# A change to a kernel

A Trainium2 kernel in raw Bass. Each change is traced through the code before it is run; then its result is given, and at the end why.

## The inputs

From the reference program:

~~~python
kernel_name = 'mk_rec_standalone_d1_rec_r8_2362e5'
_drawn_inputs = setup_inputs
def setup_inputs(seed: int=0):
    np.random.seed(seed)
    _w = jnp.asarray
    def _rec_inputs():
        import jax
        import jax.numpy as jnp
        _rk = jax.random.key(seed)
        r_x = 8.71811e-05 + 1.00005 * jax.random.normal(jax.random.fold_in(_rk, 1), (512, 39, 16), jnp.float32)
        return r_x
    r_x = _rec_inputs()
    def _L0_rec_setup():
        import jax, jax.numpy as jnp
        import numpy as np
        B, F, D = (1024, 39, 16)
        HIDDEN = [128, 128, 128]
        def _cin(x, Ws, bs):
            F0 = x.shape[1]
            h = x
            outs = []
            n = len(Ws)
            for i, (W, b) in enumerate(zip(Ws, bs)):
                L = W.shape[-1]
                Fk = h.shape[1]
                Wr = W.reshape(F0, Fk, L)
                z = jnp.einsum('bfd,bgd->bfgd', x, h)
                cur = jax.nn.relu(jnp.einsum('bfgd,fgl->bld', z, Wr) + b[None, :, None])
                if i != n - 1:
                    h = cur[:, :L // 2]
                    direct = cur[:, L // 2:]
                else:
                    direct = cur
                outs.append(direct)
            return jnp.concatenate(outs, axis=1).sum(-1)
        key = jax.random.key(seed)
        ks = jax.random.split(key, 8)
        x = jax.random.normal(ks[0], (B, F, D), dtype=jnp.float32)
        field_nums = [F]
        Ws, bs = ([], [])
        for i, L in enumerate(HIDDEN):
            fan_in = field_nums[0] * field_nums[-1]
            lim = np.sqrt(6.0 / fan_in)
            Ws.append(jax.random.uniform(ks[1 + i], (fan_in, L), jnp.float32, -lim, lim))
            bs.append(jnp.zeros((L,), jnp.float32))
            field_nums.append(L // 2)
        return {'x': x, 'W0': Ws[0], 'W1': Ws[1], 'W2': Ws[2], 'b0': bs[0], 'b1': bs[1], 'b2': bs[2]}
    _L0_rec_all = _L0_rec_setup()
    _L0_rec_in = {k: v for k, v in _L0_rec_all.items() if k in ('W0', 'W1', 'W2', 'b0', 'b1', 'b2')}
    del _L0_rec_all
    return {'r_x': r_x, 'L0_rec_W0': _L0_rec_in['W0'], 'L0_rec_W1': _L0_rec_in['W1'], 'L0_rec_W2': _L0_rec_in['W2'], 'L0_rec_b0': _L0_rec_in['b0'], 'L0_rec_b1': _L0_rec_in['b1'], 'L0_rec_b2': _L0_rec_in['b2']}
def setup_inputs(seed=0):
    import zlib
    import numpy as np
    out = dict(_drawn_inputs(seed))
    spreads = {'L0_rec_b0': (0.0, 0.1), 'L0_rec_b1': (0.0, 0.1), 'L0_rec_b2': (0.0, 0.1)}
    factors = {}
    for name, (base, spread) in spreads.items():
        noise = np.random.default_rng([zlib.crc32(name.encode()), seed]).standard_normal(out[name].shape)
        drawn = base * np.exp(spread * noise) if base else spread * noise
        out[name] = jnp.asarray(drawn.astype(out[name].dtype))
    for name, factor in factors.items():
        out[name] = (out[name] * factor).astype(out[name].dtype)
    return out
~~~

## The kernel

This version passes the check below.

~~~python
from contextlib import ExitStack
import concourse.bass as bass
from concourse import mybir
F32 = mybir.dt.float32
F32R = mybir.dt.float32r
ALU = mybir.AluOpType
ACT = mybir.ActivationFunctionType
P = 128
B = 512
D = 16
F = 39
L = 128
H = L // 2
GROUP = 2
XLOAD = 2
SPARE = F * (F + 1) // 2 - 6 * P
TILES = {0: 7, 1: 20, 2: 20}
RING = 8
LAG = {0: 5, 1: 7, 2: 7}
Q = P // 4
VV, PP, PN, V1 = (2, 0, 0), (0, 2, 0), (0, 1, 1), (1, 0, 0)
PS = PP
MIX = {0: [VV, PN, PP, V1],
       1: [VV, PN, PP, PN, VV, PN, PP, PN, PN, PS],
       2: [PP, PN, VV, PN, PP, PN, VV, PN, PN, PS]}
HALF = F // 2
TAIL = 6
ORDER = [*range(8), 9, 8]
STEPS = ([(1, g, 0) for g in ORDER] + [(2, g, -1) for g in ORDER[TAIL:]]
         + [(0, g, 1) for g in range(4)] + [(2, g, 0) for g in ORDER[:TAIL]])
STEP = {(layer, g): s for s, (layer, g, _) in enumerate(STEPS)}
A_LAST, B_LAST, C_LAST = STEP[1, ORDER[-1]], STEP[2, ORDER[-1]], STEP[0, 3]
STEADY = 1
assert len(STEPS) % RING == 0
def steps_of(i):
    if not isinstance(i, int):
        return list(range(len(STEPS)))
    return [s for s, (_, _, off) in enumerate(STEPS) if 0 <= i + off < D]
def tally(counts):
    total, at = 0, {}
    for i in range(-1, D + 1):
        for s in steps_of(i):
            total += counts(*MIX[STEPS[s][0]][STEPS[s][1]])
            at[i, s] = total
    each = sum(counts(*MIX[layer][g]) for layer, g, _ in STEPS)
    def after(i, s):
        if isinstance(i, int):
            return at[i, s]
        return (i - STEADY) * each + at[STEADY, s]
    return after
groups_over = tally(lambda v, p, n: 1)
vect_over = tally(lambda v, p, n: int(v > 0))
pool_over = tally(lambda v, p, n: int(p > 0))
rounded_over = tally(lambda v, p, n: int(v + p > 0))
def slot_of(i, s):
    return (groups_over(i if isinstance(i, int) else STEADY, s) - 1) % RING
def zh_at(slot):
    return slot // 2 * 3 + slot % 2 * 2
def tiles_of(layer, g):
    return min(GROUP, TILES[layer] - GROUP * g)
SPLIT, NATIVE = {}, {}
for _layer in (0, 1, 2):
    for _t in range(TILES[_layer]):
        _v, _p, _n = MIX[_layer][_t // GROUP]
        assert _v + _p + _n == tiles_of(_layer, _t // GROUP)
        assert _v + _p <= 2 - STEP[_layer, _t // GROUP] % 2
        _to = SPLIT if _t % GROUP < _v + _p else NATIVE
        _to[_layer, _t] = len(_to)
W2_STAGED = [6, 7, 8, 9, STEP[0, 0]]
W2_ROUNDED = [8, 9, STEP[0, 0], STEP[0, 1], STEP[0, 2]]
NATIVE_OF = {layer: [t for ly, t in NATIVE if ly == layer] for layer in MIX}
W_LOADS = 2
SPLIT_GROUPS = {layer: sum(v + p > 0 for v, p, _ in MIX[layer]) for layer in MIX}
W_PARTS = {layer: SPLIT_GROUPS[layer] + (layer > 0) for layer in MIX}
def pair_rows():
    owner = [p % Q if p < 3 * Q and p % Q < SPARE else None for p in range(P)]
    rest = [f for f in range(SPARE, F) for _ in range(3)]
    rest += range(SPARE, SPARE + sum(f is None for f in owner) - len(rest))
    rest = iter(sorted(rest))
    owner = [next(rest) if f is None else f for f in owner]
    wanted = [6 * owner.count(f) + (f < SPARE) - 1 for f in range(F)]
    has = [{(f + s) % F for s in range(1, F // 2 + 1)} for f in range(F)]
    for short in range(F):
        while len(has[short]) < wanted[short]:
            came, todo = {short: None}, [short]
            for v in todo:
                for u in range(F):
                    if u not in came and v in has[u]:
                        came[u] = v
                        todo.append(u)
            u = next(u for u in todo if len(has[u]) > wanted[u])
            while came[u] is not None:
                has[u].remove(came[u])
                has[came[u]].add(u)
                u = came[u]
    partner = [{} for _ in range(P)]
    for f in range(F):
        gs = [f, *sorted(has[f])]
        for p in (p for p in range(P) if owner[p] == f):
            for t in range(6):
                partner[p][t] = gs.pop()
        if f < SPARE:
            g = gs.pop()
            for k in range(3):
                partner[f + k * Q][6] = g
        assert not gs
    return owner, partner
def cin_kernel(nc, x3_rows, xr_rows, x_rows, w0a, w0b, w1, w1n, w2, w2n, b, ident_dram, out):
    with ExitStack() as ctx:
        def sb(name, shape, dt):
            return ctx.enter_context(nc.sbuf_tensor(name, shape, dt))
        def pb(name, shape):
            return ctx.enter_context(nc.psum_tensor(name, shape, F32))
        def sem(name):
            return ctx.enter_context(nc.semaphore(name))
        xb = [sb(f"xb{k}", [P, TILES[1], B], F32) for k in range(2)]
        xr = sb("xr", [P, TILES[0], B], F32)
        x3 = sb("x3", [P, B], F32)
        with nc.sbuf_tensor("z", [P, RING, GROUP, B], F32) as z:
            pass
        zl = sb("zl", [P, RING, GROUP, B], F32R)
        zh = sb("zh", [P, RING // 2 * 3, B], F32R)
        wh = sb("wh", [P, len(SPLIT), L], F32R)
        wl = sb("wl", [P, len(SPLIT), L], F32R)
        wn = sb("wn", [P, len(NATIVE), L], F32)
        direct01 = sb("direct01", [P, B], F32)
        direct2 = sb("direct2", [P, B], F32)
        sum01 = sb("sum01", [P, B], F32)
        sum2 = sb("sum2", [P, B], F32)
        bias = sb("bias", [P, 3], F32)
        ident = sb("ident", [P, P], F32)
        acc = {n: pb(f"acc{n}", [P, B]) for n in (0, 1, 2)}
        h = {1: pb("h_in1", [P, B]), 2: pb("h_in2", [P, B]), 0: pb("x3p", [P, B])}
        zv = pb("zv", [P, 2, B])
        stage = xb[1][:].rearrange("p t (a l) -> p (t a) l", l=L)
        stage_at = {0: 2 * TILES[0], 1: 3 * TILES[0], 2: B // L * (2 * TAIL)}
        assert stage_at[1] + TILES[1] <= stage_at[2] <= B // L * TILES[1] - TILES[2]
        x_in = [[sem(f"x_in{k}_{g}") for g in range(5)] for k in range(2)]
        xr_in = [sem(f"xr_in{g}") for g in range(2)]
        x3_in = sem("x3_in")
        x3_ready = sem("x3_ready")
        w0_in, w_in = sem("w0_in"), {1: sem("w1_in"), 2: sem("w2_in")}
        bias_in, ident_in = sem("bias_in"), sem("ident_in")
        w0_folded, w0_native = sem("w0_folded"), sem("w0_native")
        w_rounded, w_split = sem("w_rounded"), {n: sem(f"w{n}_split") for n in (0, 1, 2)}
        z_made = sem("z_made")
        zh_ready = sem("zh_ready")
        vect_split, pool_split = sem("vect_split"), sem("pool_split")
        group_used = sem("group_used")
        h_ready = {1: sem("h1_ready"), 2: sem("h2_ready")}
        acc_read = {n: sem(f"acc{n}_read") for n in (0, 1, 2)}
        added01, added2 = sem("added01"), sem("added2")
        turned, out_ready, out_done = sem("turned"), sem("out_ready"), sem("out_done")
        block = ctx.enter_context(nc.Block())
        @block.sync
        def _(sp):
            wide = XLOAD * GROUP
            x_loads = TILES[1] // wide
            def load_x(chunk, par, q):
                sp.dma_start(xb[par][:, wide * q:wide * (q + 1), :], x_rows[chunk, q, :, :, :]).then_inc(x_in[par][q], 16)
            def load_shifted(chunk, q):
                t0, t1 = wide * q, min(wide * (q + 1), TILES[0])
                sp.dma_start(xr[:, t0:t1, :], xr_rows[chunk, :, t0:t1, :]).then_inc(xr_in[q], 16)
            def load_x3(chunk):
                sp.dma_start(x3[:], x3_rows[chunk, :, :]).then_inc(x3_in, 16)
            def iteration(i, par):
                first, last = (i == 0, i == D - 2) if isinstance(i, int) else (False, False)
                if not last:
                    sp.wait_ge(x3_ready, i + 2)
                    load_x3(i + 2)
                for q in range(x_loads):
                    g = max(XLOAD * q, XLOAD * q + 1, key=ORDER.index)
                    if first:
                        split = 1 if g < TAIL else 2
                        sp.wait_ge(w_split[split], W_PARTS[split])
                    elif g < TAIL:
                        sp.wait_ge(z_made, groups_over(i - 1, STEP[2, g]))
                    else:
                        sp.wait_ge(z_made, groups_over(i, STEP[2, g]))
                    load_x(i + 1, 1 - par, q)
                if not last:
                    for q in range(2):
                        sp.wait_ge(z_made, groups_over(i, STEP[0, XLOAD * q + 1]))
                        load_shifted(i + 2, q)
            def load_weights(layer, w, w_native):
                at, n = NATIVE[layer, NATIVE_OF[layer][0]], len(NATIVE_OF[layer])
                assert [NATIVE[layer, t] for t in NATIVE_OF[layer]] == list(range(at, at + n))
                sp.dma_start(stage[:, stage_at[layer]:stage_at[layer] + TILES[layer], :], w).then_inc(w_in[layer], 16)
                sp.dma_start(wn[:, at:at + n, :], w_native).then_inc(w_in[layer], 16)
            load_x3(0)
            for q in range(2):
                load_shifted(0, q)
            load_weights(1, w1, w1n)
            sp.dma_start(bias[:], b).then_inc(bias_in, 16)
            for q in range(2):
                load_x(0, 0, q)
            sp.wait_ge(x3_ready, 1)
            load_x3(1)
            load_x(0, 0, 2)
            load_weights(2, w2, w2n)
            for q in range(3, x_loads):
                load_x(0, 0, q)
            for q in range(2):
                sp.wait_ge(z_made, groups_over(-1, STEP[0, XLOAD * q + 1]))
                load_shifted(1, q)
            sp.dma_start(ident[:], ident_dram).then_inc(ident_in, 16)
            iteration(0, 0)
            with sp.Fori(0, (D - 4) // 2) as pair:
                iteration(2 * pair + 1, 1)
                iteration(2 * pair + 2, 0)
            iteration(D - 3, 1)
            iteration(D - 2, 0)
            sp.wait_ge(out_ready, 2)
            sp.dma_start(out.rearrange("(k p) c -> p k c", p=P),
                         z[:, 0, 0:2, :].rearrange("p a (k c) -> p (a k) c", c=2 * L)).then_inc(out_done, 16)
            sp.wait_ge(out_done, 16)
        @block.vector
        def _(dve):
            def split_weights(layer, groups):
                for g in groups:
                    v, p, _ = MIX[layer][g]
                    if layer and g == HALF // GROUP:
                        at = SPLIT[layer, HALF]
                        dve.tensor_tensor(wh[H:P, at, :], stage[H:P, stage_at[layer] + HALF, :],
                                          wh[H:P, at, :].bitcast(F32), ALU.subtract).then_inc(w_split[layer], 1)
                        p = 1
                    if (layer, g) == (0, 3):
                        at = SPLIT[0, 6]
                        dve.tensor_tensor(wh[2 * Q:3 * Q, at, :], stage[2 * Q:3 * Q, stage_at[0] + 6, :],
                                          wh[2 * Q:3 * Q, at, :].bitcast(F32), ALU.subtract).then_inc(w_split[0], 1)
                    elif v + p:
                        at = SPLIT[layer, GROUP * g]
                        s0 = stage_at[layer] + GROUP * g
                        dve.tensor_tensor(wl[:, at:at + v + p, :], stage[:, s0:s0 + v + p, :],
                                          wh[:, at:at + v + p, :].bitcast(F32), ALU.subtract).then_inc(w_split[layer], 1)
            def make(i, s, par):
                layer, g, off = STEPS[s]
                v, _, _ = MIX[layer][g]
                rw, n, slot = P, tiles_of(layer, g), slot_of(i, s)
                over = groups_over(i, s)
                if layer == 0:
                    dve.wait_ge(xr_in[g // XLOAD], 16 * (i + 2))
                    if g == 0:
                        dve.wait_ge(x3_ready, i + 2)
                else:
                    nth = (i + off) // 2 if isinstance(i, int) else (i + off - (par + off) % 2) // 2
                    dve.wait_ge(x_in[(par + off) % 2][g // XLOAD], 16 * (nth + 1))
                    if g == 0:
                        dve.wait_ge(h_ready[layer], 2 * (i + 1))
                if v:
                    if not (isinstance(i, int) and vect_over(i, s) == 1):
                        dve.wait_ge(vect_split, vect_over(i, s) - 1)
                    to = zv[0:rw, 0:n, :]
                else:
                    if not (isinstance(i, int) and over <= RING):
                        dve.wait_ge(group_used, over - RING)
                    to = z[0:rw, slot, 0:n, :]
                t0 = GROUP * g
                xs = xr if layer == 0 else xb[(par + off) % 2]
                dve.tensor_tensor(to, xs[0:rw, t0:t0 + n, :], h[layer][0:rw, :].unsqueeze(1).to_broadcast([rw, n, B]),
                                  ALU.mult).then_inc(z_made, 1)
            def split(i, s):
                rw, slot = P, slot_of(i, s)
                dve.wait_ge(zh_ready, rounded_over(i, s))
                if s == C_LAST:
                    dve.tensor_tensor(zh[Q:2 * Q, zh_at(slot), :], zv[Q:2 * Q, 0, :],
                                      zh[Q:2 * Q, zh_at(slot), :].bitcast(F32), ALU.subtract).then_inc(vect_split, 1)
                    return
                dve.tensor_tensor(zl[0:rw, slot, :, :], zv[0:rw, :, :],
                                  zh[0:rw, zh_at(slot):zh_at(slot) + 2, :].bitcast(F32),
                                  ALU.subtract).then_inc(vect_split, 1)
            def iteration(i, par):
                waiting = None
                for s in steps_of(i):
                    if isinstance(i, int) and i == 0 and s in W2_ROUNDED:
                        two = W2_ROUNDED.index(s)
                        dve.wait_ge(w_rounded, SPLIT_GROUPS[0] + SPLIT_GROUPS[1] + 2 * two + 2)
                        split_weights(2, (2 * two, 2 * two + 1))
                    make(i, s, par)
                    if waiting is not None:
                        split(i, waiting)
                    layer, g, _ = STEPS[s]
                    waiting = s if MIX[layer][g][0] else None
                if waiting is not None:
                    split(i, waiting)
            dve.memset(sum01[:], 0.0).then_inc(added01, 1)
            dve.memset(sum2[:], 0.0).then_inc(added2, 1)
            dve.wait_ge(w0_in, 32)
            folded = stage_at[0]
            dve.tensor_tensor(stage[:, folded:folded + TILES[0], :], stage[:, 0:TILES[0], :],
                              stage[:, TILES[0]:2 * TILES[0], :], ALU.add).then_inc(w0_folded, 1)
            dve.wait_ge(w0_folded, 1)
            for (layer, t), at in NATIVE.items():
                if layer == 0:
                    dve.tensor_copy(wn[:, at, :], stage[:, folded + t, :]).then_inc(w0_native, 1)
            dve.wait_ge(w_rounded, SPLIT_GROUPS[0])
            split_weights(0, range(4))
            iteration(-1, 1)
            dve.wait_ge(w_rounded, SPLIT_GROUPS[0] + SPLIT_GROUPS[1])
            split_weights(1, range(10))
            iteration(0, 0)
            with dve.Fori(0, (D - 4) // 2) as pair:
                iteration(2 * pair + 1, 1)
                iteration(2 * pair + 2, 0)
            iteration(D - 3, 1)
            iteration(D - 2, 0)
            iteration(D - 1, 1)
            iteration(D, 0)
            dve.wait_ge(acc_read[2], D)
            dve.wait_ge(added2, D)
            dve.tensor_tensor(sum2[:], sum2[:], direct2[:], ALU.add).then_inc(added2, 1)
            dve.wait_ge(turned, 1)
            dve.tensor_copy(z[:, 0, 0:2, :].rearrange("p a (k c) -> p (a k) c", c=2 * L)[:, :, 0:L],
                            acc[1][:].rearrange("p (k c) -> p k c", c=L)).then_inc(out_ready, 1)
        @block.scalar
        def _(act):
            def round_weights(layer, groups):
                for g in groups:
                    v, p, _ = MIX[layer][g]
                    if v + p:
                        at = SPLIT[layer, GROUP * g]
                        s0 = stage_at[layer] + GROUP * g
                        act.activation(wh[:, at:at + v + p, :], stage[:, s0:s0 + v + p, :], ACT.Copy).then_inc(w_rounded, 1)
            def round_products(i, s):
                layer, g, _ = STEPS[s]
                v, p, _ = MIX[layer][g]
                rw, slot, k = P, slot_of(i, s), v + p
                if k == 0:
                    return
                if not (isinstance(i, int) and groups_over(i, s) <= RING):
                    act.wait_ge(group_used, groups_over(i, s) - RING)
                act.wait_ge(z_made, groups_over(i, s))
                src = zv[0:rw, 0:k, :] if v else z[0:rw, slot, 0:k, :]
                act.activation(zh[0:rw, zh_at(slot):zh_at(slot) + k, :], src, ACT.Copy).then_inc(zh_ready, 1)
            def relu_out(layer, i, h_free, group, direct):
                act.wait_ge(group_used, group)
                if layer == 1:
                    act.wait_ge(added01, i + 1)
                if h_free is not None:
                    act.wait_ge(z_made, h_free)
                for half in range(2):
                    act.activation(h[layer + 1][half * H:(half + 1) * H, :], acc[layer][0:H, :], ACT.Relu,
                                   bias=bias[0:H, layer:layer + 1]).then_inc(h_ready[layer + 1], 1)
                act.activation(direct, acc[layer][H:L, :], ACT.Relu,
                               bias=bias[H:L, layer:layer + 1]).then_inc(acc_read[layer], 1)
            def relu_last(i):
                act.wait_ge(group_used, groups_over(i, B_LAST))
                act.wait_ge(added2, i)
                act.activation(direct2[:], acc[2][:], ACT.Relu, bias=bias[:, 2:3]).then_inc(acc_read[2], 1)
            def copy_x3(i, g_done):
                act.wait_ge(x3_in, 16 * (i + 3))
                if g_done is not None:
                    act.wait_ge(z_made, g_done)
                act.activation(h[0][:], x3[:], ACT.Copy).then_inc(x3_ready, 1)
            def iteration(i):
                number = isinstance(i, int)
                for s in steps_of(i):
                    if number and i == 0 and s in W2_STAGED:
                        act.wait_ge(w_in[2], 16 * W_LOADS)
                        two = W2_STAGED.index(s)
                        round_weights(2, (2 * two, 2 * two + 1))
                    if s == A_LAST + LAG[1] or (number and i == D - 1 and s == STEP[2, 0]):
                        relu_out(1, i, None if number and i < 1 else groups_over(i, B_LAST),
                                 groups_over(i, A_LAST), direct01[H:L, :])
                    if s == B_LAST + LAG[2] and not (number and i < 1):
                        relu_last(i)
                    if s == C_LAST + LAG[0] and not (number and i > D - 2):
                        relu_out(0, i, groups_over(i, A_LAST), groups_over(i, C_LAST), direct01[0:H, :])
                    round_products(i, s)
                    if s == C_LAST and not (number and i >= D - 2):
                        copy_x3(i, groups_over(i, C_LAST))
            act.dma_start(stage[:, 0:TILES[0], :], w0a).then_inc(w0_in, 16)
            act.dma_start(stage[:, TILES[0]:2 * TILES[0], :], w0b).then_inc(w0_in, 16)
            act.wait_ge(x3_in, 16)
            act.activation(h[0][:], x3[:], ACT.Copy).then_inc(x3_ready, 1)
            act.wait_ge(w0_folded, 1)
            round_weights(0, range(4))
            for s in steps_of(-1):
                round_products(-1, s)
            act.wait_ge(w_in[1], 16 * W_LOADS)
            round_weights(1, range(10))
            act.wait_ge(bias_in, 16)
            act.wait_ge(added01, 1)
            relu_out(0, -1, None, groups_over(-1, C_LAST), sum01[0:H, :])
            copy_x3(-1, groups_over(-1, C_LAST))
            iteration(0)
            with act.Fori(0, (D - 4) // 2) as pair:
                iteration(2 * pair + 1)
                iteration(2 * pair + 2)
            iteration(D - 3)
            iteration(D - 2)
            iteration(D - 1)
            iteration(D)
            relu_last(D)
            act.wait_ge(turned, 2)
            act.activation(z[:, 0, 0:2, :].rearrange("p a (k c) -> p (a k) c", c=2 * L)[:, :, L:2 * L],
                           acc[2][:].rearrange("p (k c) -> p k c", c=L), ACT.Copy).then_inc(out_ready, 1)
        @block.gpsimd
        def _(pool):
            def split_products(i, s):
                layer, g, _ = STEPS[s]
                _, p, _ = MIX[layer][g]
                rw, slot = P, slot_of(i, s)
                if p == 0:
                    return
                pool.wait_ge(zh_ready, rounded_over(i, s))
                hi = zh[0:rw, zh_at(slot):zh_at(slot) + p, :]
                pool.tensor_tensor(zl[0:rw, slot, 0:p, :], z[0:rw, slot, 0:p, :], hi.bitcast(F32),
                                   ALU.subtract).then_inc(pool_split, 1)
            def add_last(i):
                pool.wait_ge(acc_read[2], i)
                pool.wait_ge(added2, i)
                pool.tensor_tensor(sum2[:], sum2[:], direct2[:], ALU.add).then_inc(added2, 1)
            def add_first(i):
                number = isinstance(i, int)
                lo = 0
                pool.wait_ge(acc_read[1], i + 1)
                if number and i == D - 1:
                    lo = H
                    pool.wait_ge(pool_split, pool_over(D, STEP[2, TAIL]))
                else:
                    pool.wait_ge(acc_read[0], i + 2)
                pool.wait_ge(added01, i + 1)
                pool.tensor_tensor(sum01[lo:L, :], sum01[lo:L, :], direct01[lo:L, :], ALU.add).then_inc(added01, 1)
            def iteration(i):
                number = isinstance(i, int)
                for s in steps_of(i):
                    split_products(i, s)
                    if s == 1 and not (number and i < 1):
                        add_first(i - 1)
                    if s == B_LAST + LAG[2] + 1 and not (number and i < 1):
                        add_last(i)
            for s in steps_of(-1):
                split_products(-1, s)
            pool.wait_ge(acc_read[0], 1)
            iteration(0)
            with pool.Fori(0, (D - 4) // 2) as pair:
                iteration(2 * pair + 1)
                iteration(2 * pair + 2)
            iteration(D - 3)
            iteration(D - 2)
            iteration(D - 1)
            for s in steps_of(D):
                split_products(D, s)
                if s == STEP[2, TAIL]:
                    add_first(D - 1)
                    pool.wait_ge(added01, D + 1)
        @block.tensor
        def _(pe):
            def group(i, s):
                layer, g, _ = STEPS[s]
                v, p, _ = MIX[layer][g]
                slot, n = slot_of(i, s), tiles_of(layer, g)
                number = isinstance(i, int)
                first, last = g == 0, s in (A_LAST, B_LAST, C_LAST)
                if first:
                    before_it = i + 1 if layer == 0 else i
                    if not (number and before_it < 1):
                        pe.wait_ge(acc_read[layer], before_it)
                    if number and i == (-1 if layer == 0 else 0):
                        pe.wait_ge(w_split[layer], W_PARTS[layer])
                        if layer == 0:
                            pe.wait_ge(w0_native, sum(ly == 0 for ly, _ in NATIVE))
                        else:
                            pe.wait_ge(w_in[layer], 16 * W_LOADS)
                def depth(t):
                    return P
                order = [*range(v + p, n), *range(v + p)]
                for k in order:
                    if k == v + p:
                        pe.wait_ge(z_made, groups_over(i, s))
                    elif k == 0 and v:
                        pe.wait_ge(vect_split, vect_over(i, s))
                    elif k == 0:
                        pe.wait_ge(pool_split, pool_over(i, s))
                    t = GROUP * g + k
                    d = depth(t)
                    if k >= v + p:
                        terms = [(wn[0:d, NATIVE[layer, t], :], z[0:d, slot, k, :])]
                    else:
                        at = SPLIT[layer, t]
                        hi, lo = zh[0:d, zh_at(slot) + k, :], zl[0:d, slot, k, :]
                        if (layer, t) == (0, 6):
                            terms = [(wh[:, at, :], zh[:, zh_at(slot) + k, :])]
                        elif layer and t == HALF:
                            terms = [(wh[:, at, :], hi), (wh[:, at, :], lo)]
                        else:
                            terms = [(wh[0:d, at, :], hi), (wl[0:d, at, :], hi), (wh[0:d, at, :], lo)]
                    for m, (w, zz) in enumerate(terms):
                        mm = pe.matmul(acc[layer][:], w, zz, start=first and k == order[0] and m == 0,
                                       stop=last and k == order[-1] and m == len(terms) - 1)
                mm.then_inc(group_used, 1)
            def iteration(i):
                for s in steps_of(i):
                    group(i, s)
            iteration(-1)
            iteration(0)
            with pe.Fori(0, (D - 4) // 2) as pair:
                iteration(2 * pair + 1)
                iteration(2 * pair + 2)
            iteration(D - 3)
            iteration(D - 2)
            iteration(D - 1)
            iteration(D)
            pe.wait_ge(ident_in, 16)
            for layer, total, added, count in ((1, sum01, added01, D + 1), (2, sum2, added2, D + 1)):
                pe.wait_ge(added, count)
                pe.wait_ge(acc_read[layer], D)
                for k in range(B // P):
                    mm = pe.transpose(acc[layer][:, k * L:(k + 1) * L], total[:, k * P:(k + 1) * P], ident[:])
                mm.then_inc(turned, 1)
def kernel(**inputs):
    import numpy as np
    import concourse.bacc as bacc
    from concourse.bass_utils import run_bass_kernel_spmd
    xd = np.ascontiguousarray(inputs["r_x"]).transpose(2, 1, 0)
    xr_rows = np.zeros((D, P, TILES[0], B), xd.dtype)
    x3_rows = np.zeros((D, P, B), xd.dtype)
    owner, partner = pair_rows()
    for p in range(P):
        x3_rows[:, p] = xd[:, owner[p]]
        for t, g in partner[p].items():
            xr_rows[:, p, t] = xd[:, g]
    wide = XLOAD * GROUP
    x_rows = np.stack([xd[:, 0:F:2], xd[:, [*range(1, F, 2), F - 1]]], axis=1)
    x_rows = x_rows.reshape(D, 2, TILES[1] // wide, wide, B).transpose(0, 2, 1, 3, 4)
    x_rows = np.repeat(x_rows, H, axis=2)
    w0 = np.ascontiguousarray(inputs["L0_rec_W0"])
    w0a = np.zeros((P, TILES[0], L), w0.dtype)
    w0b = np.zeros((P, TILES[0], L), w0.dtype)
    for p in range(P):
        for t, g in partner[p].items():
            w0a[p, t] = w0[owner[p] * F + g]
            if g != owner[p]:
                w0b[p, t] = w0[g * F + owner[p]]
    wt = {}
    for n in (1, 2):
        w = np.ascontiguousarray(inputs[f"L0_rec_W{n}"])
        w = np.concatenate([w, w[(F - 1) * H:]]).reshape(TILES[n], P, L).transpose(1, 0, 2)
        wt[f"w{n}"], wt[f"w{n}n"] = w, w[:, NATIVE_OF[n]]
    arrays = {"x3_rows": x3_rows, "xr_rows": xr_rows, "x_rows": x_rows, "w0a": w0a, "w0b": w0b, **wt,
              "b": np.stack([inputs[f"L0_rec_b{n}"] for n in range(3)], axis=1),
              "ident": np.eye(P, dtype=np.float32)}
    arrays = {f"in_{k}": np.ascontiguousarray(v) for k, v in arrays.items()}
    nc = bacc.Bacc("TRN2", target_bir_lowering=False, num_devices=1)
    args = [nc.dram_tensor(k, v.shape, mybir.dt.from_np(v.dtype), kind="ExternalInput").ap()
            for k, v in arrays.items()]
    args.append(nc.dram_tensor("out", (B, 2 * L), F32, kind="ExternalOutput").ap())
    cin_kernel(nc, *args)
    return run_bass_kernel_spmd(nc, [arrays], core_ids=[0]).results[0]["out"]
~~~

## The check

Each version is built for the chip and then run in the instruction-level simulator with its race detector on. The run must end, and the outputs must be finite and agree with the reference within bounds. A version can fail by a data race, a semaphore race, a deadlock, NaN or inf, wrong values, a read of memory that it has not written, or a refusal by the build. The simulator fills memory that was never written with NaN and refuses most reads of bytes that still belong to an earlier tile.

## Change 1, to the kernel above

~~~diff
--- before.py
+++ after.py
@@ -21,8 +21,8 @@
 VV, PP, PN, V1 = (2, 0, 0), (0, 2, 0), (0, 1, 1), (1, 0, 0)
 PS = PP
 MIX = {0: [VV, PN, PP, V1],
-       1: [VV, PN, PP, PN, VV, PN, PP, PN, PN, PS],
-       2: [PP, PN, VV, PN, PP, PN, VV, PN, PN, PS]}
+       1: [VV, PN, PP, PN, VV, PP, PP, PN, PN, PS],
+       2: [PP, PN, VV, PP, PP, PN, VV, PN, PN, PS]}
 HALF = F // 2
 TAIL = 6
 ORDER = [*range(8), 9, 8]
@@ -55,7 +55,7 @@
 def slot_of(i, s):
     return (groups_over(i if isinstance(i, int) else STEADY, s) - 1) % RING
 def zh_at(slot):
-    return slot // 2 * 3 + slot % 2 * 2
+    return slot * 2
 def tiles_of(layer, g):
     return min(GROUP, TILES[layer] - GROUP * g)
 SPLIT, NATIVE = {}, {}
@@ -63,7 +63,6 @@
     for _t in range(TILES[_layer]):
         _v, _p, _n = MIX[_layer][_t // GROUP]
         assert _v + _p + _n == tiles_of(_layer, _t // GROUP)
-        assert _v + _p <= 2 - STEP[_layer, _t // GROUP] % 2
         _to = SPLIT if _t % GROUP < _v + _p else NATIVE
         _to[_layer, _t] = len(_to)
 W2_STAGED = [6, 7, 8, 9, STEP[0, 0]]
@@ -119,14 +118,13 @@
         with nc.sbuf_tensor("z", [P, RING, GROUP, B], F32) as z:
             pass
         zl = sb("zl", [P, RING, GROUP, B], F32R)
-        zh = sb("zh", [P, RING // 2 * 3, B], F32R)
+        zh = sb("zh", [P, RING * 2, B], F32R)
         wh = sb("wh", [P, len(SPLIT), L], F32R)
         wl = sb("wl", [P, len(SPLIT), L], F32R)
         wn = sb("wn", [P, len(NATIVE), L], F32)
-        direct01 = sb("direct01", [P, B], F32)
-        direct2 = sb("direct2", [P, B], F32)
-        sum01 = sb("sum01", [P, B], F32)
-        sum2 = sb("sum2", [P, B], F32)
+        direct = sb("direct", [P, 2, B], F32)
+        sums = sb("sums", [P, 2, B], F32)
+        direct01, direct2, sum01, sum2 = direct[:, 0, :], direct[:, 1, :], sums[:, 0, :], sums[:, 1, :]
         bias = sb("bias", [P, 3], F32)
         ident = sb("ident", [P, P], F32)
         acc = {n: pb(f"acc{n}", [P, B]) for n in (0, 1, 2)}
@@ -149,7 +147,8 @@
         group_used = sem("group_used")
         h_ready = {1: sem("h1_ready"), 2: sem("h2_ready")}
         acc_read = {n: sem(f"acc{n}_read") for n in (0, 1, 2)}
-        added01, added2 = sem("added01"), sem("added2")
+        cleared, summed = sem("cleared"), sem("summed")
+        total01, total2 = sem("total01"), sem("total2")
         turned, out_ready, out_done = sem("turned"), sem("out_ready"), sem("out_done")
         block = ctx.enter_context(nc.Block())
         @block.sync
@@ -283,8 +282,8 @@
                     waiting = s if MIX[layer][g][0] else None
                 if waiting is not None:
                     split(i, waiting)
-            dve.memset(sum01[:], 0.0).then_inc(added01, 1)
-            dve.memset(sum2[:], 0.0).then_inc(added2, 1)
+            dve.memset(sums[:], 0.0).then_inc(cleared, 1)
+            dve.memset(direct2[:], 0.0).then_inc(cleared, 1)
             dve.wait_ge(w0_in, 32)
             folded = stage_at[0]
             dve.tensor_tensor(stage[:, folded:folded + TILES[0], :], stage[:, 0:TILES[0], :],
@@ -307,8 +306,8 @@
             iteration(D - 1, 1)
             iteration(D, 0)
             dve.wait_ge(acc_read[2], D)
-            dve.wait_ge(added2, D)
-            dve.tensor_tensor(sum2[:], sum2[:], direct2[:], ALU.add).then_inc(added2, 1)
+            dve.wait_ge(total2, 1)
+            dve.tensor_tensor(sum2[:], sum2[:], direct2[:], ALU.add).then_inc(total2, 1)
             dve.wait_ge(turned, 1)
             dve.tensor_copy(z[:, 0, 0:2, :].rearrange("p a (k c) -> p (a k) c", c=2 * L)[:, :, 0:L],
                             acc[1][:].rearrange("p (k c) -> p k c", c=L)).then_inc(out_ready, 1)
@@ -334,8 +333,8 @@
                 act.activation(zh[0:rw, zh_at(slot):zh_at(slot) + k, :], src, ACT.Copy).then_inc(zh_ready, 1)
             def relu_out(layer, i, h_free, group, direct):
                 act.wait_ge(group_used, group)
-                if layer == 1:
-                    act.wait_ge(added01, i + 1)
+                if layer == 1 and not (isinstance(i, int) and i < 1):
+                    act.wait_ge(summed, 16 * i)
                 if h_free is not None:
                     act.wait_ge(z_made, h_free)
                 for half in range(2):
@@ -345,7 +344,10 @@
                                bias=bias[H:L, layer:layer + 1]).then_inc(acc_read[layer], 1)
             def relu_last(i):
                 act.wait_ge(group_used, groups_over(i, B_LAST))
-                act.wait_ge(added2, i)
+                if isinstance(i, int) and i == D:
+                    act.wait_ge(total2, 1)
+                else:
+                    act.wait_ge(summed, 16 * i)
                 act.activation(direct2[:], acc[2][:], ACT.Relu, bias=bias[:, 2:3]).then_inc(acc_read[2], 1)
             def copy_x3(i, g_done):
                 act.wait_ge(x3_in, 16 * (i + 3))
@@ -380,7 +382,7 @@
             act.wait_ge(w_in[1], 16 * W_LOADS)
             round_weights(1, range(10))
             act.wait_ge(bias_in, 16)
-            act.wait_ge(added01, 1)
+            act.wait_ge(cleared, 2)
             relu_out(0, -1, None, groups_over(-1, C_LAST), sum01[0:H, :])
             copy_x3(-1, groups_over(-1, C_LAST))
             iteration(0)
@@ -407,34 +409,31 @@
                 hi = zh[0:rw, zh_at(slot):zh_at(slot) + p, :]
                 pool.tensor_tensor(zl[0:rw, slot, 0:p, :], z[0:rw, slot, 0:p, :], hi.bitcast(F32),
                                    ALU.subtract).then_inc(pool_split, 1)
-            def add_last(i):
-                pool.wait_ge(acc_read[2], i)
-                pool.wait_ge(added2, i)
-                pool.tensor_tensor(sum2[:], sum2[:], direct2[:], ALU.add).then_inc(added2, 1)
-            def add_first(i):
-                number = isinstance(i, int)
-                lo = 0
-                pool.wait_ge(acc_read[1], i + 1)
-                if number and i == D - 1:
-                    lo = H
-                    pool.wait_ge(pool_split, pool_over(D, STEP[2, TAIL]))
-                else:
-                    pool.wait_ge(acc_read[0], i + 2)
-                pool.wait_ge(added01, i + 1)
-                pool.tensor_tensor(sum01[lo:L, :], sum01[lo:L, :], direct01[lo:L, :], ALU.add).then_inc(added01, 1)
             def iteration(i):
                 number = isinstance(i, int)
                 for s in steps_of(i):
+                    due = s == 1 and not (number and i < 1)
+                    if due:
+                        pool.wait_ge(acc_read[0], i + 1)
+                        pool.wait_ge(acc_read[1], i)
+                        if not (number and i == 1):
+                            pool.wait_ge(acc_read[2], i - 1)
+                            pool.wait_ge(summed, 16 * (i - 1))
                     split_products(i, s)
-                    if s == 1 and not (number and i < 1):
-                        add_first(i - 1)
-                    if s == B_LAST + LAG[2] + 1 and not (number and i < 1):
-                        add_last(i)
+                    if due:
+                        pool.dma_start(sums[:], direct[:], accum_op=ALU.add).then_inc(summed, 16)
+                    if number and i == D - 1 and s == STEP[2, 5]:
+                        pool.wait_ge(acc_read[2], D - 1)
+                        pool.wait_ge(summed, 16 * (D - 1))
+                        pool.tensor_tensor(sum2[:], sum2[:], direct2[:], ALU.add).then_inc(total2, 1)
             for s in steps_of(-1):
                 split_products(-1, s)
+            pool.wait_ge(cleared, 2)
             pool.wait_ge(acc_read[0], 1)
             iteration(0)
-            with pool.Fori(0, (D - 4) // 2) as pair:
+            iteration(1)
+            iteration(2)
+            with pool.Fori(1, (D - 4) // 2) as pair:
                 iteration(2 * pair + 1)
                 iteration(2 * pair + 2)
             iteration(D - 3)
@@ -443,8 +442,11 @@
             for s in steps_of(D):
                 split_products(D, s)
                 if s == STEP[2, TAIL]:
-                    add_first(D - 1)
-                    pool.wait_ge(added01, D + 1)
+                    pool.wait_ge(acc_read[1], D)
+                    pool.wait_ge(pool_split, pool_over(D, STEP[2, TAIL]))
+                    pool.wait_ge(total2, 1)
+                    pool.tensor_tensor(sum01[H:L, :], sum01[H:L, :], direct01[H:L, :], ALU.add).then_inc(total01, 1)
+                    pool.wait_ge(total01, 1)
         @block.tensor
         def _(pe):
             def group(i, s):
@@ -503,7 +505,7 @@
             iteration(D - 1)
             iteration(D)
             pe.wait_ge(ident_in, 16)
-            for layer, total, added, count in ((1, sum01, added01, D + 1), (2, sum2, added2, D + 1)):
+            for layer, total, added, count in ((1, sum01, total01, 1), (2, sum2, total2, 2)):
                 pe.wait_ge(added, count)
                 pe.wait_ge(acc_read[layer], D)
                 for k in range(B // P):
@@ -542,7 +544,7 @@
               "b": np.stack([inputs[f"L0_rec_b{n}"] for n in range(3)], axis=1),
               "ident": np.eye(P, dtype=np.float32)}
     arrays = {f"in_{k}": np.ascontiguousarray(v) for k, v in arrays.items()}
-    nc = bacc.Bacc("TRN2", target_bir_lowering=False, num_devices=1)
+    nc = bacc.Bacc("TRN2", target_bir_lowering=False, num_devices=1, dynamic_dma_scratch_size=4096)
     args = [nc.dram_tensor(k, v.shape, mybir.dt.from_np(v.dtype), kind="ExternalInput").ap()
             for k, v in arrays.items()]
     args.append(nc.dram_tensor("out", (B, 2 * L), F32, kind="ExternalOutput").ap())
~~~

### Trace

1. The diff, hunk by hunk.
 - `MIX`: layer 1 group 5 and layer 2 group 3 go from PN to PP.
 - `zh_at` becomes `slot * 2`; one assert goes; `zh` grows from 12 to 16 rows.
 - `direct01`/`direct2` and `sum01`/`sum2` become views of `direct` and `sums`, each [128, 2, 512].
 - Semaphores `added01`, `added2` give way to `cleared`, `summed`, `total01`, `total2`.
 - Vector: the memsets cover `sums` and `direct2`; the last add uses `total2`.
 - Scalar: `relu_out`, `relu_last` and the prologue change their waits.
 - Pool: `add_last` and `add_first` go, replaced by one accumulating DMA per iteration, two final adds, and iterations 1 and 2 peeled before `Fori(1, 6)`.
 - Tensor: the final waits become `total01` 1 and `total2` 2.
 - Build: `dynamic_dma_scratch_size=4096`.

2. Space, in bytes per partition. SPLIT holds 6+16+16 = 38 tiles and NATIVE 1+4+4 = 9. `xb` 81920, `xr` 14336, `x3` 2048, `z`/`zl` sharing 32768, `zh` 32768, `wh`+`wl`+`wn` 85 × 512 = 43520, `direct` 4096, `sums` 4096, `ident` 512, `bias` 12. The sum is 216076. The Trainium skill's SBUF page gives 224 KiB active less a 16 KiB descriptor scratch, which is 212992 and would be too little. With a scratch of 4096 the room is about 225,000, leaving about 9,000. It fits. The DMA needs few descriptors: 128 rows of 4096 contiguous bytes.

3. Does the new MIX upset a count? Every group still has v+p > 0, so SPLIT_GROUPS stays 4, 10, 10 and W_PARTS 4, 11, 11. `pool_over` counts p > 0, true of PN and PP alike. NATIVE_OF[1] = [3, 7, 15, 17] and NATIVE_OF[2] = [3, 11, 15, 17], minus what PN places: layer 2 has PN at groups 1, 5, 7, 8, so tiles 3, 11, 15, 17. The indices are consecutive, so the assert in `load_weights` holds, and the host slices `w[:, NATIVE_OF[n]]` with the same lists. The DMA shapes agree.

4. Do the new PP groups read something unready? For them `order` is [0, 1]; k = 0 waits for `pool_split`, whose instruction waited for `zh_ready`. Pool writes `zl[slot, 0:2]` over `z[slot, 0:2]`, after the scalar engine read it. `wl` for both tiles comes from `split_weights` with v+p = 2. All operands are written.

5. Do `zh` rows collide? Slot 7 uses rows 14 and 15 of 16, each slot owning two rows. Reuse is gated by `act.wait_ge(group_used, groups_over(i, s) - RING)`. The removed assert served the 3-row packing of odd slots, which no longer exists.

6. What must be written before the first DMA, at i = 1, step 1? It reads all of `direct`. Rows 0:64 of `direct01` come from relu_out(0, 0), making `acc_read[0]` 2; the wait is i+1 = 2. Rows 64:128 come from relu_out(1, 0), `acc_read[1]` 1; the wait is 1. `direct2` is zero from the memset, `cleared` 2, on which Pool waits. `sums` is cleared, then `sum01[0:H]` is written by relu_out(0, -1), after the scalar wait for `cleared` 2. No unwritten byte is read.

7. Are the sums complete? Layer 0 has chunk 0 written directly and DMAs 1..15 adding relu_out(0, 0..14), chunks 1..15. Layer 1: the DMAs add relu_out(1, 0..14), and Pool's last add takes relu_out(1, 15). Layer 2: DMA 1 adds zeros, DMAs 2..15 add relu_last(1..14), Pool adds relu_last(15) at step 23 of iteration 15, vector adds relu_last(16). Each is added once.

8. Can a direct buffer be overwritten while DMA i reads it? relu_out(1, i), at step 16, waits `summed` 16·i. relu_last(i), at step 20, waits the same. relu_out(0, i), at step 22, has no such wait for `direct01[0:H]`. Is that a race? The scalar queue has already passed the wait at step 16 of the same iteration, so DMA i has finished reading. For i = 0 no DMA exists. For i = 15 layer 1's relu comes at step 18 and waits 240. Closed by that preceding wait.

9. Do two accumulating DMAs overlap? DMA i waits `summed` 16·(i-1), except i = 1 with none before it. The Trainium skill's DMA page warns that an accumulate loses a write landing between its read and its write, and that only the full increment means landed. In a middle trip, i = 6: wait 80, after five DMAs. One is in flight. Intermediate counts cannot satisfy a wait early: DMA i+1 needs `acc_read[0]` i+2, incremented at scalar step 22, after both scalar waits for 16·i. No other increment can meet those waits.

10. Is there a cycle? Pool now waits before split_products(i, 1). The latest of its needs is relu_out(0, i-1), scalar step 22 of iteration i-1. That needs `group_used` through step 17 and roundings of steps 18 to 21, whose slots were freed eight groups earlier. Pool has already done every split of iteration i-1. The scalar wait at step 16 needs DMA i, issued after the rounding of step 1, long past. No cycle.

11. Loop bounds: Pool runs 0, 1, 2, then pairs 1..5 for i = 3..12, then 13, 14, 15. The other engines run pairs 0..5 for i = 1..12. The same range is covered, and `slot_of` for integer i = 1, 2 gives s mod 8 as the symbolic form does, since 24 groups per iteration divide by 8.

12. The tail. Pool waits `acc_read[2]` 15 and `summed` 240, adds, and `total2` becomes 1. relu_last(16) waits `total2` 1 before overwriting `direct2`. Vector waits `acc_read[2]` 16 and `total2` 1, then makes it 2; it cannot supply the first increment. Pool adds `sum01[H:L]` after `acc_read[1]` 16 and makes `total01` 1. The tensor engine reads all 128 rows of `sum01` after `total01` 1. Are rows 0:64 covered? The Pool instruction follows its wait for `summed` 240, so yes.

13. Legality: the accumulating DMA is issued from Pool, which the Trainium skill's DMA page requires, SBUF to SBUF in fp32, each destination element named once, 1024 elements per row against the 2048 it gives. The views index as access patterns, as `stage` does.

14. Weighing: no fault was found. The riskiest new access is the DMA read of `direct01[0:H]` against relu_out(0, i), closed by `act.wait_ge(summed, 16 * i)` at step 16. A remaining doubt is how the builder treats the smaller scratch. The forecast is that the check is passed.

Verdict before the run: it passes the check (chance of passing: 85 in 100).

### Result

The version passed the check. It also gave the right result on a Trainium2 chip.

## Why change 1 passed

A near version failed with a data race:

~~~text
RaceCondition: Serialization hazard (Pool instruction with Q7 core 4 reading SBUF partitions 64-79 then Pool instruction with Q7 core 0 reading SBUF partitions 64-79): the earlier instruction is Pool instruction #306 and engine Pool is only synchronized with Pool instructions through #305 when the current instruction issues; two Q7 cores both reading, or both writing, the same 16 SBUF partitions at the same time can corrupt data and hang the Pool engine (seen on trn2 hardware). Make the Pool engine wait for the earlier instruction's completion before it issues the current one.
Earlier instruction:
[cut]
~~~

From that version to this one:

~~~diff
--- before.py
+++ after.py
@@ -445,4 +445,5 @@
                     pool.wait_ge(acc_read[1], D)
                     pool.wait_ge(pool_split, pool_over(D, STEP[2, TAIL]))
+                    pool.wait_ge(total2, 1)
                     pool.tensor_tensor(sum01[H:L, :], sum01[H:L, :], direct01[H:L, :], ALU.add).then_inc(total01, 1)
                     pool.wait_ge(total01, 1)
~~~

The weakest place is the Pool tail. In iteration 15, after the split of `STEP[2, 5]`, Pool adds `sum2` over 128 partitions from start 0, so core 4 reads 64-79. In iteration 16, `STEP[2, TAIL]` is a VV group, so `split_products` returns at `p == 0`. Pool's next compute instruction is the add on `sum01[H:L, :]`. Its operands start at partition 64, so core 0 reads 64-79.

The wait on `pool_split` covers every earlier split but not the `sum2` add, which increments `total2`. The line that covers it is `pool.wait_ge(total2, 1)`. Vector raises `total2` to 2 only after its own wait for 1, so the first increment is Pool's.

Without that line, the near version was refused: core 4, then core 0, reading 64-79, with Pool synchronized only through #305 while #306 is the earlier instruction. The message as printed does not name the operands; #306 is the `sum2` add, since the `pool_split` wait covers every split before it and the differing line waits on the semaphore that only this Pool instruction increments; the cores and partitions fit too.

The rule is the message's: two Q7 cores must not both read, or both write, the same 16 partitions at once. The Trainium skill's GPSIMD page adds that consecutive Pool instructions are no barrier between cores. Afterwards `pool.wait_ge(total01, 1)` protects the following full-height split. This version also gave the right result on a chip.

The trace in hindsight. The outcome was right, but the deciding hazard was not examined. Step 12 lists the `sum2` add and the `sum01[H:L]` add, yet treats `total2` only as data order for scalar and vector. It does not ask which Q7 cores read partitions 64-79, nor name Pool's own wait on `total2`. Step 14 ranks the DMA read of `direct01[0:H]` highest; its closure by the step 16 wait is sound, but the near failure lay elsewhere.

The 216076 bytes, the about 9,000 left, steps 16, 20, 22 and 23, and the waits 80 and 240 all hold. The pass settles step 14's doubt about the smaller scratch.

To carry over. When a Pool compute instruction starts at a partition other than its predecessor's, map cores from each operand's start and check that Pool waits for the predecessor's completion; a wait on another Pool semaphore may leave that instruction uncovered.
